# Spreading the edge-sort unpacking over the layer-2 aggregation loop, and reordering expert matmuls and outputs in the GAT edge pipeline

A Trainium2 kernel in raw Bass, reviewed for correctness before it was run.

## The reference

~~~python
import numpy as np
import jax
import jax.numpy as jnp
def _softmax(x, axis=-1):
    return jax.nn.softmax(x, axis=axis)
def _gelu(x):
    return jax.nn.gelu(x, approximate=True)
def _silu(x):
    return jax.nn.silu(x)
def _sigmoid(x):
    return jax.nn.sigmoid(x)
def _layernorm(x, axis=-1, eps=1e-05):
    m = jnp.mean(x, axis=axis, keepdims=True)
    v = jnp.var(x, axis=axis, keepdims=True)
    return (x - m) / jnp.sqrt(v + eps)
def _scatter_add(tgt, idx, src, axis=0):
    return tgt.at[idx].add(src)
def _segment_sum(src, seg, n):
    return jax.ops.segment_sum(src, seg, n)
kernel_name = 'mk_gnn_ffn_d1_gnn_r8_c5cccf'
def setup_inputs(seed: int=0):
    np.random.seed(seed)
    _w = jnp.asarray
    def _rec_inputs():
        import jax
        import jax.numpy as jnp
        _gk = jax.random.key(seed)
        x = 0.0002542 + 0.9999 * jax.random.normal(jax.random.fold_in(_gk, 1), (6250, 256), jnp.float32)
        src = jax.random.randint(jax.random.fold_in(_gk, 2), (100000,), 0, 6250, jnp.int32)
        dst = jnp.minimum((6250 * jax.random.uniform(jax.random.fold_in(_gk, 3), (100000,)) ** 2.0).astype(jnp.int32), 49999)
        _o = jnp.argsort(dst, stable=True)
        src = src[_o]
        dst = dst[_o]
        return (x, src, dst)
    x, src, dst = _rec_inputs()
    def _L0_gnn_setup():
        import jax, jax.numpy as jnp
        import numpy as np
        N_NODES = 6250
        def _gcn_layer(src, dst, h, W, b):
            ones = jnp.ones(src.shape[0], dtype=h.dtype)
            deg_out = jnp.clip(jax.ops.segment_sum(ones, src, num_segments=N_NODES), 1.0)
            deg_in = jnp.clip(jax.ops.segment_sum(ones, dst, num_segments=N_NODES), 1.0)
            h = h * (deg_out ** (-0.5))[:, None]
            msg = h[src]
            agg = jax.ops.segment_sum(msg, dst, num_segments=N_NODES)
            agg = agg * (deg_in ** (-0.5))[:, None]
            return agg @ W + b
        key = jax.random.key(seed)
        k = jax.random.split(key, 7)
        E = 200000
        in_dim, hid_dim, out_dim = (256, 256, 256)
        src = jax.random.randint(k[0], (E,), 0, N_NODES)
        dst = jax.random.randint(k[1], (E,), 0, N_NODES)
        emb = jax.random.normal(k[2], (N_NODES, in_dim), dtype=jnp.float32)
        W1 = jax.random.normal(k[3], (in_dim, hid_dim), dtype=jnp.float32) * (1.0 / np.sqrt(in_dim))
        b1 = jnp.zeros((hid_dim,), dtype=jnp.float32)
        W2 = jax.random.normal(k[4], (hid_dim, out_dim), dtype=jnp.float32) * (1.0 / np.sqrt(hid_dim))
        b2 = jnp.zeros((out_dim,), dtype=jnp.float32)
        return {'src': src, 'dst': dst, 'emb': emb, 'W1': W1, 'b1': b1, 'W2': W2, 'b2': b2}
    _L0_gnn_all = _L0_gnn_setup()
    _L0_gnn_in = {k: v for k, v in _L0_gnn_all.items() if k in ('W1', 'b1', 'W2', 'b2')}
    del _L0_gnn_all
    def _L0_ffn_setup():
        import jax, jax.numpy as jnp
        import numpy as np
        B, N, D = (16, 512, 256)
        NUM_EXPERTS, TOP_K, HEADS = (4, 2, 4)
        N_EDGES = 131072
        LN_EPS = 1e-05
        def _layernorm(x, g, b):
            mu = x.mean(-1, keepdims=True)
            var = ((x - mu) ** 2).mean(-1, keepdims=True)
            return (x - mu) * jax.lax.rsqrt(var + LN_EPS) * g + b
        def _forward(x, edge_index, W_gat, att_src, att_dst, b_gat, ln_gamma, ln_beta, W1, b1, W2, b2):
            Bc, Nc, Dc = x.shape
            M = Bc * Nc
            x_flat = x.reshape(M, Dc)
            h = (x_flat @ W_gat).reshape(M, HEADS, NUM_EXPERTS)
            loops = jnp.arange(M, dtype=edge_index.dtype)
            src = jnp.concatenate([edge_index[0], loops])
            dst = jnp.concatenate([edge_index[1], loops])
            a_src = (h * att_src).sum(-1)
            a_dst = (h * att_dst).sum(-1)
            e = jax.nn.leaky_relu(a_src[src] + a_dst[dst], negative_slope=0.2)
            e_max = jax.ops.segment_max(e, dst, num_segments=M)
            ee = jnp.exp(e - e_max[dst])
            denom = jax.ops.segment_sum(ee, dst, num_segments=M)
            alpha = ee / (denom[dst] + 1e-16)
            msg = h[src] * alpha[:, :, None]
            agg = jax.ops.segment_sum(msg, dst, num_segments=M).reshape(M, HEADS * NUM_EXPERTS) + b_gat
            scores = _layernorm(agg, ln_gamma, ln_beta).reshape(M, HEADS, NUM_EXPERTS).mean(1)
            scores = scores.reshape(Bc, Nc, NUM_EXPERTS)
            topk_s, topk_i = jax.lax.top_k(scores, TOP_K)
            w = jax.nn.softmax(topk_s, axis=-1)
            out = jnp.zeros_like(x)
            for ei in range(NUM_EXPERTS):
                g = jnp.where(topk_i == ei, w, 0.0).sum(-1)
                hh = jax.nn.gelu(x @ W1[ei] + b1[ei], approximate=False)
                out = out + g[..., None] * (hh @ W2[ei] + b2[ei])
            return out
        key = jax.random.key(seed)
        ks = jax.random.split(key, 8)
        s = 0.05
        return {'x': jax.random.normal(ks[0], (B, N, D), jnp.float32), 'W_gat': jax.random.normal(ks[1], (D, HEADS * NUM_EXPERTS), jnp.float32) * s, 'att_src': jax.random.normal(ks[2], (HEADS, NUM_EXPERTS), jnp.float32) * s, 'att_dst': jax.random.normal(ks[3], (HEADS, NUM_EXPERTS), jnp.float32) * s, 'b_gat': jnp.zeros((HEADS * NUM_EXPERTS,), jnp.float32), 'ln_gamma': jnp.ones((HEADS * NUM_EXPERTS,), jnp.float32), 'ln_beta': jnp.zeros((HEADS * NUM_EXPERTS,), jnp.float32), 'W1': jax.random.normal(ks[4], (NUM_EXPERTS, D, 2 * D), jnp.float32) * s, 'b1': jnp.zeros((NUM_EXPERTS, 2 * D), jnp.float32), 'W2': jax.random.normal(ks[5], (NUM_EXPERTS, 2 * D, D), jnp.float32) * s, 'b2': jnp.zeros((NUM_EXPERTS, D), jnp.float32), 'edge_index': jax.random.randint(ks[6], (2, N_EDGES), 0, B * N, jnp.int32)}
    _L0_ffn_all = _L0_ffn_setup()
    _L0_ffn_in = {k: v for k, v in _L0_ffn_all.items() if k in ('W_gat', 'att_src', 'att_dst', 'b_gat', 'ln_gamma', 'ln_beta', 'W1', 'b1', 'W2', 'b2', 'edge_index')}
    del _L0_ffn_all
    return {'x': x, 'src': src, 'dst': dst, 'L0_gnn_W1': _L0_gnn_in['W1'], 'L0_gnn_b1': _L0_gnn_in['b1'], 'L0_gnn_W2': _L0_gnn_in['W2'], 'L0_gnn_b2': _L0_gnn_in['b2'], 'L0_ffn_W_gat': _L0_ffn_in['W_gat'], 'L0_ffn_att_src': _L0_ffn_in['att_src'], 'L0_ffn_att_dst': _L0_ffn_in['att_dst'], 'L0_ffn_b_gat': _L0_ffn_in['b_gat'], 'L0_ffn_ln_gamma': _L0_ffn_in['ln_gamma'], 'L0_ffn_ln_beta': _L0_ffn_in['ln_beta'], 'L0_ffn_W1': _L0_ffn_in['W1'], 'L0_ffn_b1': _L0_ffn_in['b1'], 'L0_ffn_W2': _L0_ffn_in['W2'], 'L0_ffn_b2': _L0_ffn_in['b2'], 'L0_ffn_edge_index': _L0_ffn_in['edge_index']}
def reference(x, src, dst, L0_gnn_W1, L0_gnn_b1, L0_gnn_W2, L0_gnn_b2, L0_ffn_W_gat, L0_ffn_att_src, L0_ffn_att_dst, L0_ffn_b_gat, L0_ffn_ln_gamma, L0_ffn_ln_beta, L0_ffn_W1, L0_ffn_b1, L0_ffn_W2, L0_ffn_b2, L0_ffn_edge_index):
    import jax
    import jax.numpy as jnp
    def _L0_gnn_ref(src, dst, emb, W1, b1, W2, b2):
        import jax, jax.numpy as jnp
        import numpy as np
        N_NODES = 6250
        def _gcn_layer(src, dst, h, W, b):
            ones = jnp.ones(src.shape[0], dtype=h.dtype)
            deg_out = jnp.clip(jax.ops.segment_sum(ones, src, num_segments=N_NODES), 1.0)
            deg_in = jnp.clip(jax.ops.segment_sum(ones, dst, num_segments=N_NODES), 1.0)
            h = h * (deg_out ** (-0.5))[:, None]
            msg = h[src]
            agg = jax.ops.segment_sum(msg, dst, num_segments=N_NODES)
            agg = agg * (deg_in ** (-0.5))[:, None]
            return agg @ W + b
        h = _gcn_layer(src, dst, emb, W1, b1)
        h = jax.nn.relu(h)
        h = _gcn_layer(src, dst, h, W2, b2)
        return h
    def _L0_ffn_ref(x, W_gat, att_src, att_dst, b_gat, ln_gamma, ln_beta, W1, b1, W2, b2, edge_index):
        import jax, jax.numpy as jnp
        import numpy as np
        B, N, D = (16, 512, 256)
        NUM_EXPERTS, TOP_K, HEADS = (4, 2, 4)
        N_EDGES = 131072
        LN_EPS = 1e-05
        def _layernorm(x, g, b):
            mu = x.mean(-1, keepdims=True)
            var = ((x - mu) ** 2).mean(-1, keepdims=True)
            return (x - mu) * jax.lax.rsqrt(var + LN_EPS) * g + b
        def _forward(x, edge_index, W_gat, att_src, att_dst, b_gat, ln_gamma, ln_beta, W1, b1, W2, b2):
            Bc, Nc, Dc = x.shape
            M = Bc * Nc
            x_flat = x.reshape(M, Dc)
            h = (x_flat @ W_gat).reshape(M, HEADS, NUM_EXPERTS)
            loops = jnp.arange(M, dtype=edge_index.dtype)
            src = jnp.concatenate([edge_index[0], loops])
            dst = jnp.concatenate([edge_index[1], loops])
            a_src = (h * att_src).sum(-1)
            a_dst = (h * att_dst).sum(-1)
            e = jax.nn.leaky_relu(a_src[src] + a_dst[dst], negative_slope=0.2)
            e_max = jax.ops.segment_max(e, dst, num_segments=M)
            ee = jnp.exp(e - e_max[dst])
            denom = jax.ops.segment_sum(ee, dst, num_segments=M)
            alpha = ee / (denom[dst] + 1e-16)
            msg = h[src] * alpha[:, :, None]
            agg = jax.ops.segment_sum(msg, dst, num_segments=M).reshape(M, HEADS * NUM_EXPERTS) + b_gat
            scores = _layernorm(agg, ln_gamma, ln_beta).reshape(M, HEADS, NUM_EXPERTS).mean(1)
            scores = scores.reshape(Bc, Nc, NUM_EXPERTS)
            topk_s, topk_i = jax.lax.top_k(scores, TOP_K)
            w = jax.nn.softmax(topk_s, axis=-1)
            out = jnp.zeros_like(x)
            for ei in range(NUM_EXPERTS):
                g = jnp.where(topk_i == ei, w, 0.0).sum(-1)
                hh = jax.nn.gelu(x @ W1[ei] + b1[ei], approximate=False)
                out = out + g[..., None] * (hh @ W2[ei] + b2[ei])
            return out
        return _forward(x, edge_index, W_gat, att_src, att_dst, b_gat, ln_gamma, ln_beta, W1, b1, W2, b2)
    x = x + _L0_gnn_ref(src, dst, _layernorm(x, axis=-1), L0_gnn_W1, L0_gnn_b1, L0_gnn_W2, L0_gnn_b2)
    x = x + _L0_ffn_ref(_layernorm(x, axis=-1)[None], L0_ffn_W_gat, L0_ffn_att_src, L0_ffn_att_dst, L0_ffn_b_gat, L0_ffn_ln_gamma, L0_ffn_ln_beta, L0_ffn_W1, L0_ffn_b1, L0_ffn_W2, L0_ffn_b2, L0_ffn_edge_index)[0]
    return x
_drawn_inputs = setup_inputs
def setup_inputs(seed=0):
    import zlib
    import numpy as np
    out = dict(_drawn_inputs(seed))
    spreads = {'L0_gnn_b1': (0.0, 0.1),
     'L0_gnn_b2': (0.0, 0.1),
     'L0_ffn_b_gat': (0.0, 0.1),
     'L0_ffn_ln_gamma': (1.0, 0.2),
     'L0_ffn_ln_beta': (0.0, 0.1),
     'L0_ffn_b1': (0.0, 0.1),
     'L0_ffn_b2': (0.0, 0.1)}
    factors = {'L0_ffn_att_dst': 7.678}
    for name, (base, spread) in spreads.items():
        noise = np.random.default_rng([zlib.crc32(name.encode()), seed]).standard_normal(out[name].shape)
        drawn = base * np.exp(spread * noise) if base else spread * noise
        out[name] = jnp.asarray(drawn.astype(out[name].dtype))
    for name, factor in factors.items():
        out[name] = (out[name] * factor).astype(out[name].dtype)
    return out
~~~

## The kernel before

This version passed the check below.

Parts that the change does not touch are left out, as marked.

~~~python
import concourse.bass as bass
from concourse import mybir
from contextlib import ExitStack
F32, BF16, I32 = mybir.dt.float32, mybir.dt.bfloat16, mybir.dt.int32
ALU = mybir.AluOpType
ACT = mybir.ActivationFunctionType
AX = mybir.AxisListType.X
RMAX = bass.bass_isa.ReduceOp.max
P = 128
N = 6250
D = 256
DC = D // P
NT = (N + P - 1) // P
NFULL = N // P
NREST = N - NFULL * P
E = 100000
ET = (E + P - 1) // P
EFULL = E // P
EREST = E - EFULL * P
GT = 4
SETS = 4
NG = -(-ET // GT)
NG += -NG % SETS
NGP = NG + 1
HT = 16
WIN = P
AGGC = N + WIN + (-(N + WIN)) % P
EF = 131072
FT = EF // P
HEADS, NE = 4, 4
HE = HEADS * NE
HID = 512
FC = HID // P
PIECES = 3
VAL = HE + HEADS
BT = 4
FG = FT // BT
ST = 2
TT = ST * BT
FSTEPS = FT // TT
FI = -(-(2 * NT) // SETS)
IDLE = FI * SETS - 2 * NT
FM = FI * SETS * ST
KEEP = NT - NT // 4 * 3
NOUT = NT - KEEP
BITS = 13
WORD = 0x40000000
EPS = 1e-5
WIDE = 16.0
NEG = -1.0e30
CAP = 32.0
def program(nc, x, src, src_rest, dst, dst_rest, w1, b1, w2, b2, w_gat, att_src, att_dst, b_gat,
            ln_gamma, ln_beta, ew1, eb1, ew2, eb2, esrc, edst, out):
    table1 = nc.dram_tensor("table1", (NT * P, D), F32).ap()
    table2 = nc.dram_tensor("table2", (NT * P, D), F32).ap()
    node_tab = nc.dram_tensor("node_tab", (NT * P, VAL), F32).ap()
    dest_tab = nc.dram_tensor("dest_tab", (AGGC, PIECES * 2 * HEADS), BF16).ap()
    yx_dram = nc.dram_tensor("yx_dram", (NT, P, (NE + 1) * D), F32).ap()
    with ExitStack() as top:
        def sb(name, shape, dt=F32, ctx=top):
            return ctx.enter_context(nc.sbuf_tensor(name, shape, dt))
# ... lines 62 to 138 left out
def semaphores(nc, c):
    mine = []
    def sem(name):
        mine.append(nc.alloc_semaphore(name))
# ... lines 143 to 148 left out
class Sorter:
    COL = FT.bit_length() - 1
    ROW = P.bit_length() - 1
    LEVELS = COL + ROW
    BLK = FT // P
    CHANGES = 2 * ROW + 1
# ... lines 155 to 160 left out
    def vector_steps(self, dve):
# ... lines 162 to 168 left out
        def exchange(j):
# ... lines 170 to 176 left out
            wait()
        def negate(*parts):
            nonlocal count
            for part, by in parts:
                last = v.tensor_scalar(part, part, by, None, ALU.mult)
            last.then_inc(self.stage_done, 1)
# ... lines 183 to 198 left out
        for level in range(1, self.COL + 1):
            for j in reversed(range(level)):
                exchange(j)
                yield
            if level < self.COL - 1:
                negate((flips(key[cur], level), -1.0))
# ... lines 205 to 207 left out
        for level in range(self.COL + 1, self.LEVELS + 1):
# ... lines 209 to 213 left out
            if level < self.LEVELS:
                negate((row_bits(4, 1 << (level - 1 - self.COL))[:, :, 1:3, :], -1.0))
            else:
                negate((row_bits(2, P // 2)[:, :, 1, :], -1.0))
            for j in reversed(range(shift, level)):
                exchange(j - self.COL if j >= self.COL else j - shift + self.ROW)
                yield
            change()
            for j in reversed(range(shift)):
                exchange(j)
                yield
        change()
        self.result = key[cur]
    def transposes(self, pe, n):
        src = self.key[self.source(n)]
        pe.wait_ge(self.ready, n + 1)
        for r in range(self.BLK):
# ... lines 231 to 233 left out
            if r % half == half - 1:
                last.then_inc(self.turned, 1)
    def before(self, n):
        exchanges = self.COL * (self.COL + 1) // 2
        for c in range(1, n + 1):
            level = self.COL + 1 + (c - 1) // 2
            exchanges += level - self.ROW if c % 2 else self.ROW
        return exchanges
    def source(self, n):
        return (self.before(n) + n) % 2
def prologue(g, src, src_rest, dst, dst_rest, ws, bs, esrc, edst):
    nc, x_sb, iota, ident = g["nc"], g["x_sb"], g["iota"], g["ident"]
    src_f, dst_i, rel, dst_left = g["src_f"], g["dst_i"], g["rel"], g["dst_left"]
    with ExitStack() as c:
        def sb(name, shape, dt=F32):
            return c.enter_context(nc.sbuf_tensor(name, shape, dt))
        sem = semaphores(nc, c)
        EC = NG * GT
# ... lines 252 to 260 left out
        edst_i = g["ed"]["rel"][:, :].bitcast(I32)
        ones = sb("ones", [1, P])
        row_f = sb("row_f", [1, NG])
        iota_t = sb("iota_t", [P, P, HT], BF16)
        oh_lo = [sb(f"oh_lo{s}", [P, P, HT], BF16) for s in range(2)]
# ... lines 266 to 274 left out
        ps_deg = c.enter_context(nc.psum_tensor("ps_deg", [P, 512], F32))
        ps_win = c.enter_context(nc.psum_tensor("ps_win", [P, 512], F32))
        names = ("fill", "src", "dst", "fedges", "x", "w", "iota", "iota2", "ch", "keys", "win", "oh", "used",
                 "sum", "mean", "var", "sd", "deg", "sdeg", "ab", "ta", "tv", "tst", "far", "farall")
        S = {n: sem("s_" + n) for n in names}
        b = c.enter_context(nc.Block())
        NH = EC // HT
        TS = 7
        assert NH * HT == EC and NH % 2 == 1 and NT % TS == 0
        @b.sync
        def _(sp):
# ... lines 286 to 304 left out
        def _(pool):
            nc.gpsimd.iota(iota[:, :], pattern=[[1, P]], base=0, channel_multiplier=0,
                           allow_small_or_imprecise_dtypes=True).then_inc(S["iota"], 1)
            nc.gpsimd.iota(g["tile_base"][:, :], pattern=[[P, NT]], base=0, channel_multiplier=0,
                           allow_small_or_imprecise_dtypes=True).then_inc(S["iota2"], 1)
            nc.gpsimd.iota(row_no[:, :], pattern=[[0, 1]], base=0, channel_multiplier=1,
                           allow_small_or_imprecise_dtypes=True).then_inc(S["iota2"], 1)
            nc.gpsimd.memset(ident[:, :], 0.0).then_inc(S["iota2"], 1)
            pool.wait_ge(S["iota2"], 3)
# ... lines 314 to 319 left out
        def _(dve):
            v = nc.vector
            step = Chain(dve, S["ch"])
            v.memset(x_sb[:, NFULL, :], 0.0)
            v.memset(src_i[:, EFULL:EC], -1)
            v.memset(dst_i[:, EFULL:EC], -1).then_inc(S["fill"], 1)
            v.memset(zero[:, :], 0.0)
            v.memset(ones[:, :], 1.0)
            v.memset(rel[:, EC:NGP * GT], -1.0)
            v.memset(g["dst_hi"][:, EC:NGP * GT], -1.0)
# ... lines 330 to 352 left out
            dve.wait_ge(S["used"], NH + 2)
            step(v.tensor_scalar(g["rs_out"][:, :], ps_deg[:, 0:NT], 1.0, None, ALU.max))
            dve.sem_inc(S["deg"], 1)
            dve.wait_ge(S["sdeg"], 1)
# ... lines 357 to 365 left out
            step(v.tensor_copy(dst_left[:, :], dst_i[:, :]))
            step(v.tensor_copy(row_f[:, :], dst_left[0:1, 0:EC:GT]))
            dve.sem_inc(S["keys"], 1)
            dve.wait_ge(S["win"], 1)
            step(v.tensor_tensor(rel[:, 0:EC].rearrange("p (g t) -> p g t", t=GT),
                                 dst_left[:, :].rearrange("p (g t) -> p g t", t=GT),
                                 ps_win[:, 0:NG].unsqueeze(2).to_broadcast([P, NG, GT]), ALU.subtract))
            mark_left(v, step, rel[:, 0:EC], dst_left[:, :], tmp[:, :], far[:, :], far_max[:, 0:1])
            dve.sem_inc(S["far"], 1)
# ... lines 375 to 390 left out
        def _(act):
            A = nc.scalar
# ... lines 393 to 422 left out
        def _(pe):
            pe.wait_ge(S["ch"], 1)
            nc.tensor.matmul(ps_deg[:, 0:NT], zero[:, :], zero[:, 0:NT], start=True, stop=False,
                             skip_group_check=True).then_inc(S["used"], 2)
            def count(n, s):
                pe.wait_ge(S["oh"], n + 1)
                for t in range(HT):
                    last = nc.tensor.matmul(ps_deg[:, 0:NT], oh_lo[s][:, :, t], oh_hi[s][:, :, t],
                                            start=False, stop=False, skip_group_check=True)
                last.then_inc(S["used"], 1)
            with pe.Fori(0, NH // 2) as i:
# ... lines 434 to 436 left out
            pe.wait_ge(S["keys"], 1)
            nc.tensor.matmul(ps_win[:, 0:NG], ones[:, :], row_f[:, :], start=True, stop=True).then_inc(S["win"], 1)
def aggregate(g, layer):
    nc, agg, iota = g["nc"], g["agg"], g["iota"]
    table = g["table1"] if layer == 1 else g["table2"]
    rel, src_f, dst_i, dst_left = g["rel"], g["src_f"], g["dst_i"], g["dst_left"]
    hist = layer == 1
    with ExitStack() as c:
        def sb(name, shape, dt=F32):
            return c.enter_context(nc.sbuf_tensor(f"{name}_{layer}", shape, dt))
# ... lines 447 to 457 left out
        ps = [c.enter_context(nc.psum_tensor(f"ps_agg{s}_{layer}", [P, 512], F32)) for s in range(SETS)]
        ps_deg = c.enter_context(nc.psum_tensor(f"ps_in_{layer}", [P, 512], F32))
# ... lines 460 to 466 left out
        l_idx, l_gath, l_oh, l_sum, l_add, l_ch = (sem(f"left_{n}") for n in ("idx", "gath", "oh", "sum", "add", "ch"))
        s_deg, s_sdeg = sem("s_deg"), sem("s_sdeg")
        sorting = layer == 2
        if sorting:
            ed = g["ed"]
            sorter = Sorter(nc, g["key"], g["odd"], lambda n: c.enter_context(nc.psum_tensor(n, [P, 512], F32)),
                            sem, g["ident"])
            far_max = sb("far_max_e", [P, 2])
            row_f = sb("row_fe", [1, FG])
            ones = sb("ones_e", [1, P])
            s_row, s_win, s_far, s_all, s_tail = sem("e_row"), sem("e_win"), sem("e_far"), sem("e_all"), sem("e_tail")
            PER_ITER = 4
        b = c.enter_context(nc.Block())
        @b.scalar
        def _(act):
            with act.Fori(0, NG // SETS) as i:
                for s in range(SETS):
                    act.wait_ge(summed, i * SETS + s + 1)
                    nc.scalar.activation(idx[s][:, :], src_f[:, bass.ds(i * (SETS * GT) + s * GT, GT)],
                                         ACT.Copy).then_inc(idx_ready, 1)
            if hist:
                act.wait_ge(s_deg, 1)
                nc.scalar.activation(left_rel[:, 0:GT], zero[:, 0:GT], ACT.Sqrt)
                nc.scalar.activation(g["dst_hi"][:, 0:NT], g["rs_in"][:, :], ACT.Sqrt).then_inc(s_sdeg, 1)
            left = act.value_load(g["left_i"][0:1, 0:1], min_val=0, max_val=1)
            with act.If(left > 0):
                with act.Fori(0, NG) as k:
                    act.wait_ge(l_sum, k * NT + 1)
                    nc.scalar.activation(idx[0][:, :], src_f[:, bass.ds(k * GT, GT)], ACT.Copy).then_inc(l_idx, 1)
            act.sem_inc(l_ch, 1)
        @b.gpsimd
        def _(pool):
            def gathers(s, done):
                for t in range(GT):
                    nc.gpsimd.indirect_dma_start(msg[s][:, t, :], None, table,
                                                 bass.IndirectOffsetOnAxis(ap=idx[s][:, t:t + 1], axis=0)
                                                 ).then_inc(done, 16)
            with pool.Fori(0, NG // SETS) as i:
                for s in range(SETS):
                    pool.wait_ge(idx_ready, i * SETS + s + 1)
                    pool.nop(nofuse=True)
                    gathers(s, gathered[s])
            if sorting:
                pool.wait_ge(s_far, 1)
                nc.gpsimd.partition_all_reduce(far_max[:, 1:2], far_max[:, 0:1], P, RMAX).then_inc(s_all, 1)
            left = pool.value_load(g["left_i"][0:1, 0:1], min_val=0, max_val=1)
            with pool.If(left > 0):
                with pool.Fori(0, NG) as k:
                    pool.wait_ge(l_idx, k + 1)
                    pool.nop(nofuse=True)
                    gathers(0, l_gath)
            pool.sem_inc(l_ch, 1)
        @b.vector
        def _(dve):
            v = nc.vector
            v.memset(zero[:, :], 0.0).then_inc(zeroed, 1)
            v.memset(agg[:, :, :], 0.0).then_inc(chain, 1)
            def unpack(dve, v):
                step = Chain(dve, s_tail)
                word = sorter.result[:, :].bitcast(I32).rearrange("q (r p) -> q p r", p=P)
                spare = g["key"][0] if sorter.result is g["key"][1] else g["key"][1]
                spare_i = spare[:, :].bitcast(I32)
                by_tile = lambda a: a.rearrange("q (p r) -> q p r", p=P)
                step(v.tensor_single_scalar(by_tile(ed["src_i"][:, :]), word, (1 << BITS) - 1, op=ALU.bitwise_and))
                step(v.tensor_scalar(by_tile(spare_i), word, BITS, (1 << BITS) - 1, ALU.arith_shift_right, ALU.bitwise_and))
                step(v.tensor_copy(ed["left"][:, :], spare_i))
                step(v.tensor_scalar(row_f[:, :], ed["left"][0:1, 0:FT:BT], float(N), None, ALU.min))
                step(v.tensor_copy(ed["win_i"][:, :], row_f[:, :]))
                step(v.memset(ones[:, :], 1.0))
                dve.sem_inc(s_row, 1)
                dve.wait_ge(s_win, 1)
                step(v.tensor_tensor(ed["rel"][:, :].rearrange("p (g t) -> p g t", t=BT),
                                     ed["left"][:, :].rearrange("p (g t) -> p g t", t=BT),
                                     ps_deg[:, 0:FG].unsqueeze(2).to_broadcast([P, FG, BT]), ALU.subtract))
                mark_left(v, step, ed["rel"][:, :], ed["left"][:, :], spare[:, :], sorter.result[:, :],
                          far_max[:, 0:1], FM * BT)
                dve.sem_inc(s_far, 1)
                dve.wait_ge(s_all, 1)
                step(v.tensor_copy(ed["left_i"][:, :], far_max[:, 1:2]))
            def onehots(k, s):
                for t in range(GT):
                    last = v.tensor_scalar(oh[s][:, t, :], iota[:, 0:WIN], rel[:, bass.ds(k * GT + t, 1)], None, ALU.is_equal)
                if hist:
                    for t in range(GT):
                        v.tensor_scalar(oh_lo[s][:, t, :], g["iota_bf"][:, :], g["dst_lo"][:, bass.ds(k * GT + t, 1)],
                                        None, ALU.is_equal)
                    last = v.tensor_tensor(oh_hi[s][:, :, :], iota[:, 0:NT].unsqueeze(1).to_broadcast([P, GT, NT]),
                                           g["dst_hi"][:, bass.ds(k * GT, GT)].unsqueeze(2).to_broadcast([P, GT, NT]),
                                           ALU.is_equal)
                last.then_inc(oh_ready, 1)
# ... lines 557 to 563 left out
                    w = dve.value_load(dst_i[0:1, bass.ds(k * GT, 1)], min_val=0, max_val=N - 1)
                    win = agg[:, :, bass.ds(w, WIN)]
                    v.tensor_tensor(win, win, ps[s][:, 0:D].rearrange("p (c n) -> p c n", c=DC),
                                    ALU.add).then_inc(chain, 1)
            onehots(0, 0)
            if not sorting:
                with dve.Fori(0, NG // SETS) as i:
                    iteration(i)
            else:
                steps = sorter.vector_steps(dve)
                for i in range(NG // SETS):
                    iteration(i)
                    for _ in range(PER_ITER):
                        next(steps, None)
                unpack(dve, v)
            if hist:
                v.tensor_scalar(g["rs_in"][:, :], ps_deg[:, 0:NT], 1.0, None, ALU.max).then_inc(s_deg, 1)
                dve.wait_ge(s_sdeg, 1)
                v.reciprocal(g["rs_in"][:, :], g["dst_hi"][:, 0:NT]).then_inc(s_deg, 1)
            left = dve.value_load(g["left_i"][0:1, 0:1], min_val=0, max_val=1)
            with dve.If(left > 0):
                dve.wait_ge(chain, NG + 1)
                with dve.Fori(0, NG) as k:
                    with dve.Fori(0, NT) as t:
                        n = k * NT + t
                        dve.wait_ge(l_add, n + 1)
                        v.tensor_scalar(left_rel[:, :], dst_left[:, bass.ds(k * GT, GT)],
# ... lines 591 to 602 left out
        def _(pe):
            t_ = nc.tensor
            pe.wait_ge(zeroed, 1)
            t_.matmul(ps_deg[:, 0:NT], zero[:, :], zero[:, 0:NT], start=True, stop=False,
                      skip_group_check=True).then_inc(summed, SETS)
            def sums(s):
                for h in range(DC):
                    for t in range(GT):
                        last = t_.matmul(ps[s][:, h * WIN:(h + 1) * WIN], msg[s][:, t, h * P:(h + 1) * P], oh[s][:, t, :],
                                         start=(t == 0), stop=(t == GT - 1), skip_group_check=True)
                return last
            def iteration(i):
                for s in range(SETS):
                    k = i * SETS + s
                    pe.wait_ge(oh_ready, k + 1)
                    if hist:
                        for t in range(GT):
                            t_.matmul(ps_deg[:, 0:NT], oh_lo[s][:, t, :], oh_hi[s][:, t, :], start=False, stop=False,
                                      skip_group_check=True)
                    pe.wait_ge(gathered[s], (i + 1) * (16 * GT))
                    sums(s).then_inc(summed, 1)
            if not sorting:
                with pe.Fori(0, NG // SETS) as i:
                    iteration(i)
            else:
                turn = 0
                for i in range(NG // SETS):
                    iteration(i)
                    while turn < sorter.CHANGES and sorter.before(turn) <= (i + 1) * PER_ITER - 1:
                        sorter.transposes(pe, turn)
                        turn += 1
                assert turn == sorter.CHANGES
                pe.wait_ge(s_row, 1)
                t_.matmul(ps_deg[:, 0:FG], ones[:, :], row_f[:, :], start=True, stop=True,
                          skip_group_check=True).then_inc(s_win, 1)
            left = pe.value_load(g["left_i"][0:1, 0:1], min_val=0, max_val=1)
            pe.sem_inc(l_sum, 1)
            pe.sem_inc(l_add, 1)
            with pe.If(left > 0):
                with pe.Fori(0, NG) as k:
                    pe.wait_ge(l_gath, (k + 1) * (16 * GT))
                    pe.nop(nofuse=True)
                    with pe.Fori(0, NT) as t:
                        pe.wait_ge(l_oh, (k * NT + t) * 2 + 2)
                        sums(0).then_inc(l_sum, 1)
            pe.sem_inc(l_ch, 1)
def transform(g):
    nc, agg, x_sb = g["nc"], g["agg"], g["x_sb"]
    w, bias = g["w"][0], g["b"][0]
    B = 4
    R = 14
    TS = 7
    assert NT % TS == 0 and R % TS == 0
    with ExitStack() as c:
        sem = semaphores(nc, c)
        lin = c.enter_context(nc.sbuf_tensor("lin", [P, B, D], F32))
        hid = c.enter_context(nc.sbuf_tensor("hid", [P, R, D], F32))
        ps = [c.enter_context(nc.psum_tensor(f"ps_lin{s}", [P, 512], F32)) for s in range(B)]
# ... lines 661 to 698 left out
def finish_nodes(g, node, node_tab, dest_tab, yx_dram, w_gat, att_src, att_dst, expert, expert_in):
# ... lines 700 to 702 left out
    B = 4
    TB = 7
    NB = NT // TB
    assert NB * TB == NT
    with ExitStack() as c:
        def sb(name, shape, dt=F32):
            return c.enter_context(nc.sbuf_tensor(name, shape, dt))
# ... lines 710 to 727 left out
        ps_x = [c.enter_context(nc.psum_tensor(f"ps_x{s}", [P, 512], F32)) for s in range(B)]
        ps_t = [c.enter_context(nc.psum_tensor(f"ps_t{s}", [P, 512], F32)) for s in range(2)]
        ps_h = [c.enter_context(nc.psum_tensor(f"ps_h{s}", [P, 512], F32)) for s in range(2)]
        S = {n: sem("n_" + n) for n in
# ... lines 732 to 789 left out
        def _(dve):
            v = nc.vector
            step = Chain(dve, S["ch"])
            v.memset(spare[:, :], 0.0)
            def features(k):
# ... lines 795 to 858 left out
        def _(act):
            A = nc.scalar
# ... lines 861 to 877 left out
        def _(pe):
            mm = nc.tensor.matmul
            def project(u):
                pe.wait_ge(S["xt"], u + 1)
                k, i = divmod(u, TB)
                if i == 0 and k >= 2:
                    pe.wait_ge(S["hc"], k - 1)
                for c_ in range(DC):
                    last = mm(ps_h[k % 2][:, i * HE:(i + 1) * HE], xt[:, c_, u * P:(u + 1) * P], wg[:, c_, :],
                              start=(c_ == 0), stop=(c_ == DC - 1), skip_group_check=True)
                if i == TB - 1:
                    last.then_inc(S["h"], 1)
# ... lines 890 to 912 left out
def own_guards(nc, node, ident, iota, tile_base, ed, node_tab, dest_tab):
    as_, ad, top = node["as_"], node["ad"], node["top"]
    with ExitStack() as c:
        def sb(name, shape, dt=F32):
            return c.enter_context(nc.sbuf_tensor(name, shape, dt))
# ... lines 918 to 929 left out
        ps = [c.enter_context(nc.psum_tensor(f"ps_g{h}", [P, 512], F32)) for h in range(HEADS)]
        ps_m = c.enter_context(nc.psum_tensor("ps_gm", [P, 512], F32))
# ... lines 932 to 949 left out
        def _(pool):
            def gather(k, L):
                pool.wait_ge(L["idx"], k + 1)
                pool.nop(nofuse=True)
                for t in range(BT):
                    nc.gpsimd.indirect_dma_start(rows[:, t, :], None, node_tab, bass.IndirectOffsetOnAxis(
# ... lines 956 to 976 left out
        def _(dve):
            v = nc.vector
            step = Chain(dve, g_ch)
            def terms(k, L):
                dve.wait_ge(L["gath"], (k + 1) * (16 * BT))
# ... lines 982 to 999 left out
            with cond(dve):
# ... lines 1001 to 1004 left out
                L = loops[0]
                with dve.Fori(0, FG) as k:
                    terms(k, L)
                    v.tensor_copy(rel[:, :], ed["rel"][:, bass.ds(k * BT, BT)]).then_inc(L["rel"], 1)
                    w = dve.value_load(ed["win_i"][0:1, bass.ds(k, 1)], min_val=0, max_val=N)
                    maximum(k, L, k, w)
                with left(dve):
                    L = loops[1]
                    with dve.Fori(0, FG) as k:
                        terms(k, L)
                        dve.nop(nofuse=True)
                        with dve.Fori(0, NT) as t:
                            v.tensor_scalar(rel[:, :], ed["left"][:, bass.ds(k * BT, BT)], tile_base[:, bass.ds(t, 1)],
# ... lines 1018 to 1033 left out
        def _(pe):
# ... lines 1035 to 1042 left out
            with cond(pe):
                with pe.Fori(0, FG) as k:
                    maximum(k, loops[0])
                with left(pe):
                    with pe.Fori(0, FG) as k:
                        with pe.Fori(0, NT) as t:
                            maximum(k * NT + t, loops[1])
# ... lines 1050 to 1061 left out
def gat_edges(nc, xt, node, ident, iota_bf, tile_base, ed, node_tab, dest_tab, yx_dram,
              b_gat, ln_gamma, ln_beta, expert, out):
    with ExitStack() as c:
        def sb(name, shape, dt=F32, ctx=c):
            return ctx.enter_context(nc.sbuf_tensor(name, shape, dt))
        def pb(name, ctx=c):
            return ctx.enter_context(nc.psum_tensor(name, [P, 512], F32))
        def sem(name, ctx=c):
            return ctx.enter_context(nc.semaphore(name))
        sums = sb("sums", [PIECES * VAL, AGGC])
        y_keep = sb("y_keep", [P, KEEP, NE * D])
        with ExitStack() as m:
            w1, w2, b1, b2 = (expert[n] for n in ("w1", "w2", "b1", "b2"))
            EP = 2
            W = PIECES * 2 * HEADS
# ... lines 1077 to 1090 left out
            ps_t = m.enter_context(nc.psum_tensor("ps_et", [P, TT * P], BF16))
# ... lines 1092 to 1095 left out
            S = {n: sem("e_" + n, m) for n in
# ... lines 1097 to 1117 left out
            L = {n: sem("l_" + n, m) for n in
# ... lines 1119 to 1143 left out
            def _(pool):
                with pool.Fori(0, FI) as i:
                    for s in range(SETS):
                        pool.wait_ge(S["idx"], i * SETS + s + 1)
                        pool.nop(nofuse=True)
                        gathers(s, gath[s])
                left = pool.value_load(ed["left_i"][0:1, 0:1], min_val=0, max_val=1)
                with pool.If(left > 0):
                    with pool.Fori(0, FSTEPS) as k:
                        pool.wait_ge(L["idx"], k + 1)
                        pool.nop(nofuse=True)
                        gathers(0, L["gath"])
            @b.scalar
            def _(act):
                A = nc.scalar
# ... lines 1159 to 1179 left out
                def body(i, last=False):
                    for s in range(SETS):
                        j = i * SETS + s
                        if not last or s + 3 < SETS:
                            act.wait_ge(S["row"], j + 1)
                            act.wait_ge(S["ad"], j + SETS)
                            stage(j + 3, (s + 3) % SETS, S["idx"])
                            windows(j + 3, (s + 3) % SETS)
                        if not last or s < SETS - IDLE:
                            for p in range(EP):
                                gelu(j * EP + p, (s * EP + p) % NE)
                        if not last or s + 2 < SETS:
                            turned(j + 2, (s + 2) % SETS)
                        if not last or s + 1 < SETS:
                            weights(j + 1, (s + 1) % SETS)
                for j in range(3):
# ... lines 1196 to 1200 left out
                with act.Fori(0, FI - 1) as i:
                    body(i)
                body(FI - 1, last=True)
                left = act.value_load(ed["left_i"][0:1, 0:1], min_val=0, max_val=1)
                with act.If(left > 0):
# ... lines 1206 to 1215 left out
            def _(dve):
# ... lines 1217 to 1257 left out
                def evacuate(j, s):
                    dve.wait_ge(S["used"], j + SETS + 1)
                    for g in range(ST):
# ... lines 1261 to 1264 left out
                        v.tensor_tensor(to, to, ps_sum[s % 2][0:PIECES * VAL, g * WIN:(g + 1) * WIN],
                                        ALU.add).then_inc(S["ev"], 1)
                def output(n, e, tile=None):
                    dve.wait_ge(S["ymm"], n + 3)
                    if tile is None:
                        dve.wait_ge(S["yfree"], n + 1)
                        to = y_sb[:, e, :]
                    else:
                        to = y_keep[:, bass.ds(tile - NOUT, 1), e * D:(e + 1) * D].rearrange("p a d -> p (a d)")
                    v.tensor_tensor(to, ps_y[e % 2][:, 0:D], b2[:, e, :], ALU.add).then_inc(S["y"], 1)
                def step_exponents(i, j, s):
                    dve.wait_ge(gath[s], (i + 1) * (16 * TT))
                    dve.wait_ge(S["ad"], j + SETS + 1)
                    exponents(s, S["zch"], j, S["z"])
                def body(i, first=False, last=False, keep=False):
                    for s in range(SETS):
                        j = i * SETS + s
                        dve.wait_ge(S["e"], j + 1)
                        dve.wait_ge(S["used"], j + SETS - 1)
                        weighted(s, S["vch"], j, S["row"], S["val"])
                        if not last or s + 3 < SETS:
                            onehots(j + 3, (s + 3) % SETS)
                        if not first or s > 0:
                            evacuate(j - 1, (s - 1) % SETS)
                            if not last or s - 1 < SETS - IDLE:
                                tile = i * (SETS * EP // NE) + (s - 1) * EP // NE
                                for p in range(EP):
                                    output((j - 1) * EP + p, ((s - 1) * EP + p) % NE,
                                           tile if keep and s > 0 or keep == 2 else None)
                        if not last or s + 1 < SETS:
                            step_exponents(i if s + 1 < SETS else i + 1, j + 1, (s + 1) % SETS)
                for j in range(3):
                    onehots(j, j)
                step_exponents(0, 0, 0)
                body(0, first=True)
                KI = NOUT // (SETS * EP // NE)
                with dve.Fori(1, KI) as i:
                    body(i)
                body(KI, keep=1)
                with dve.Fori(KI + 1, FI - 1) as i:
                    body(i, keep=2)
                dve.wait_ge(S["yfree"], NOUT * NE + NE)
                body(FI - 1, last=True, keep=2)
                evacuate(FI * SETS - 1, SETS - 1)
                left = dve.value_load(ed["left_i"][0:1, 0:1], min_val=0, max_val=1)
# ... lines 1310 to 1336 left out
            def _(pe):
# ... lines 1338 to 1347 left out
                def destinations(s, half, done):
                    for t in range(TT):
                        last = mm(ps_ad[:, t * W:(t + 1) * W], oh_t[half][:, t, :], win[s][:, t // BT, :],
                                  start=True, stop=True, skip_group_check=True)
                    last.then_inc(done, 1)
                def add_up(s, half, done):
                    for t in range(TT):
                        g = t // BT
                        last = mm(ps_sum[half][0:PIECES * VAL, g * WIN:(g + 1) * WIN],
                                  piece[half][:, t, :, :].rearrange("p c v -> p (c v)"), oh[s][:, t, :],
                                  start=(t % BT == 0), stop=(t % BT == BT - 1), skip_group_check=True)
                    last.then_inc(done, 1)
                def step_turn(j, s):
# ... lines 1361 to 1368 left out
                def step_sums(j, s):
                    pe.wait_ge(S["val"], j + 1)
                    pe.wait_ge(S["ev"], j * ST + ST)
                    add_up(s, s % 2, S["used"])
                def up(tile, n, e):
                    pe.wait_ge(S["hh"], n + 1)
                    for f in range(FC):
                        for h in range(DC):
                            last = mm(ps_h[e % 2][:, f * P:(f + 1) * P], w1[:, h, e, f * P:(f + 1) * P],
                                      xt[:, h, bass.ds(tile * P, P)], start=(h == 0), stop=(h == DC - 1), skip_group_check=True)
                    last.then_inc(S["h"], 1)
                def down(n, e):
                    pe.wait_ge(S["hh"], n + 3)
                    pe.wait_ge(S["y"], n + 1)
                    for f in range(FC):
                        last = mm(ps_y[e % 2][:, 0:D], hid[e % 2][:, f, :], w2[:, e, f, :], start=(f == 0),
                                  stop=(f == FC - 1), skip_group_check=True)
                    last.then_inc(S["ymm"], 1)
                def body(i, first=False, last=False):
                    for s in range(SETS):
                        j = i * SETS + s
                        if not last or s < SETS - IDLE:
                            for p in range(EP):
                                up(i * (SETS * EP // NE) + s * EP // NE, j * EP + p, (s * EP + p) % NE)
                        if not last or s + 2 < SETS:
                            step_turn(j + 2, (s + 2) % SETS)
                        if not last or s + 1 < SETS:
                            step_destinations(i if s + 1 < SETS else i + 1, j + 1, (s + 1) % SETS)
                        if (not first or s > 0) and (not last or s - 1 < SETS - IDLE):
                            for p in range(EP):
                                down((j - 1) * EP + p, ((s - 1) * EP + p) % NE)
                        step_sums(j, s)
                pe.wait_ge(S["id"], 1)
                step_turn(0, 0)
                step_turn(1, 1)
                step_destinations(0, 0, 0)
                body(0, first=True)
                with pe.Fori(1, FI - 1) as i:
                    body(i)
                body(FI - 1, last=True)
                left = pe.value_load(ed["left_i"][0:1, 0:1], min_val=0, max_val=1)
                with pe.If(left > 0):
                    with pe.Fori(0, FSTEPS) as k:
# ... lines 1412 to 1421 left out
def route(nc, c, sb, pb, sem, sums, xt, y_keep, w1, node, ident, yx_dram, b_gat, ln_gamma, ln_beta, out):
    TG = 3
    F = 3
    Q = NOUT // TG
    QI = 2 * F
    S = sb("S", [P, NT, VAL])
# ... lines 1428 to 1435 left out
    x_keep = w1[:, :, :, :].rearrange("p c e f -> p (c e f)")[:, 0:KEEP * D].rearrange("p (a d) -> p a d", d=D)
    assert F * TG * (NE + 1) * D <= DC * AGGC and Q * TG == NOUT and Q % QI == 0 and KEEP == Q + 1
    yx = xt[:, :, :].rearrange("p c n -> p (c n)")[:, 0:F * TG * (NE + 1) * D].rearrange("p (a d) -> p a d", d=(NE + 1) * D)
    PV = PIECES * VAL
    PB = 512 // PV
# ... lines 1441 to 1484 left out
    def _(pe):
        for t in range(NT):
            last = nc.tensor.transpose(ps[t // PB][:, (t % PB) * PV:(t % PB + 1) * PV], sums[:, t * P:(t + 1) * P],
                                       ident[0:PV, 0:PV])
            if t % PB == PB - 1 or t == NT - 1:
                last.then_inc(r_tr, 1)
    @b.vector
    def _(dve):
        v = nc.vector
        step = Chain(dve, r_ch)
        for i, bank in enumerate(ps):
            n = min(PB, NT - i * PB)
# ... lines 1497 to 1527 left out
        for e in range(NE):
            for o in range(NE):
                if o == e:
                    continue
                step(v.tensor_tensor(gt[:, :, 0], sc[:, :, o], sc[:, :, e], ALU.is_ge if o < e else ALU.is_gt))
                step(v.tensor_tensor(cnt[:, :, e], cnt[:, :, e], gt[:, :, 0], ALU.add))
        step(v.tensor_scalar(cnt[:, :, :], cnt[:, :, :], 2.0, None, ALU.is_lt))
# ... lines 1535 to 1565 left out
_OUTS = [((N, D), "float32")]
def kernel(**inputs):
# ... lines 1568 to 1588 left out
    for name, v in arrays.items():
        v = _np.ascontiguousarray(v)
        ins[f"in_{name}"] = v
        args.append(nc.dram_tensor(f"in_{name}", v.shape, _mybir.dt.from_np(v.dtype), kind="ExternalInput").ap())
    for i, (shape, dtype) in enumerate(_OUTS):
        args.append(nc.dram_tensor(f"out_{i}", shape, _mybir.dt.from_np(_np.dtype(dtype)), kind="ExternalOutput").ap())
# ... lines 1595 to 1598 left out
~~~

## The change

The tail of the edge sort used to run on VectorE after the whole second aggregation loop, with a round trip to TensorE and another to GpSimd. It becomes a three-part generator whose first two parts are slotted into iterations after the sort has ended, with the window-broadcast matmul placed between them, so that these latencies hide behind remaining gather work. In the GAT edge loop, VectorE computes the next step's exponents before it evacuates expert outputs. TensorE alternates `up` and `down` matmuls so that each pair waits for the same gelu.

~~~diff
--- before.py
+++ after.py
@@ -475,8 +475,10 @@
             row_f = sb("row_fe", [1, FG])
             ones = sb("ones_e", [1, P])
             s_row, s_win, s_far, s_all, s_tail = sem("e_row"), sem("e_win"), sem("e_far"), sem("e_all"), sem("e_tail")
             PER_ITER = 4
+            UNPACK = -(-(sorter.before(sorter.CHANGES - 1) + 1) // PER_ITER)
+            assert UNPACK + 2 < NG // SETS
         b = c.enter_context(nc.Block())
         @b.scalar
         def _(act):
             with act.Fori(0, NG // SETS) as i:
@@ -520,10 +522,9 @@
         def _(dve):
             v = nc.vector
             v.memset(zero[:, :], 0.0).then_inc(zeroed, 1)
             v.memset(agg[:, :, :], 0.0).then_inc(chain, 1)
-            def unpack(dve, v):
-                step = Chain(dve, s_tail)
+            def unpack(step):
                 word = sorter.result[:, :].bitcast(I32).rearrange("q (r p) -> q p r", p=P)
                 spare = g["key"][0] if sorter.result is g["key"][1] else g["key"][1]
                 spare_i = spare[:, :].bitcast(I32)
                 by_tile = lambda a: a.rearrange("q (p r) -> q p r", p=P)
@@ -533,15 +534,17 @@
                 step(v.tensor_scalar(row_f[:, :], ed["left"][0:1, 0:FT:BT], float(N), None, ALU.min))
                 step(v.tensor_copy(ed["win_i"][:, :], row_f[:, :]))
                 step(v.memset(ones[:, :], 1.0))
                 dve.sem_inc(s_row, 1)
+                yield
                 dve.wait_ge(s_win, 1)
                 step(v.tensor_tensor(ed["rel"][:, :].rearrange("p (g t) -> p g t", t=BT),
                                      ed["left"][:, :].rearrange("p (g t) -> p g t", t=BT),
                                      ps_deg[:, 0:FG].unsqueeze(2).to_broadcast([P, FG, BT]), ALU.subtract))
                 mark_left(v, step, ed["rel"][:, :], ed["left"][:, :], spare[:, :], sorter.result[:, :],
                           far_max[:, 0:1], FM * BT)
                 dve.sem_inc(s_far, 1)
+                yield
                 dve.wait_ge(s_all, 1)
                 step(v.tensor_copy(ed["left_i"][:, :], far_max[:, 1:2]))
             def onehots(k, s):
                 for t in range(GT):
@@ -572,11 +575,17 @@
             else:
                 steps = sorter.vector_steps(dve)
                 for i in range(NG // SETS):
                     iteration(i)
-                    for _ in range(PER_ITER):
-                        next(steps, None)
-                unpack(dve, v)
+                    if i < UNPACK:
+                        for _ in range(PER_ITER):
+                            next(steps, None)
+                    elif i == UNPACK:
+                        parts = unpack(Chain(dve, s_tail))
+                        next(parts)
+                    elif i == UNPACK + 2:
+                        next(parts)
+                next(parts, None)
             if hist:
                 v.tensor_scalar(g["rs_in"][:, :], ps_deg[:, 0:NT], 1.0, None, ALU.max).then_inc(s_deg, 1)
                 dve.wait_ge(s_sdeg, 1)
                 v.reciprocal(g["rs_in"][:, :], g["dst_hi"][:, 0:NT]).then_inc(s_deg, 1)
@@ -630,12 +639,13 @@
                     iteration(i)
                     while turn < sorter.CHANGES and sorter.before(turn) <= (i + 1) * PER_ITER - 1:
                         sorter.transposes(pe, turn)
                         turn += 1
+                    if i == UNPACK + 1:
+                        pe.wait_ge(s_row, 1)
+                        t_.matmul(ps_deg[:, 0:FG], ones[:, :], row_f[:, :], start=True, stop=True,
+                                  skip_group_check=True).then_inc(s_win, 1)
                 assert turn == sorter.CHANGES
-                pe.wait_ge(s_row, 1)
-                t_.matmul(ps_deg[:, 0:FG], ones[:, :], row_f[:, :], start=True, stop=True,
-                          skip_group_check=True).then_inc(s_win, 1)
             left = pe.value_load(g["left_i"][0:1, 0:1], min_val=0, max_val=1)
             pe.sem_inc(l_sum, 1)
             pe.sem_inc(l_add, 1)
             with pe.If(left > 0):
@@ -1285,15 +1295,15 @@
                         if not last or s + 3 < SETS:
                             onehots(j + 3, (s + 3) % SETS)
                         if not first or s > 0:
                             evacuate(j - 1, (s - 1) % SETS)
-                            if not last or s - 1 < SETS - IDLE:
-                                tile = i * (SETS * EP // NE) + (s - 1) * EP // NE
-                                for p in range(EP):
-                                    output((j - 1) * EP + p, ((s - 1) * EP + p) % NE,
-                                           tile if keep and s > 0 or keep == 2 else None)
                         if not last or s + 1 < SETS:
                             step_exponents(i if s + 1 < SETS else i + 1, j + 1, (s + 1) % SETS)
+                        if (not first or s > 0) and (not last or s - 1 < SETS - IDLE):
+                            tile = i * (SETS * EP // NE) + (s - 1) * EP // NE
+                            for p in range(EP):
+                                output((j - 1) * EP + p, ((s - 1) * EP + p) % NE,
+                                       tile if keep and s > 0 or keep == 2 else None)
                 for j in range(3):
                     onehots(j, j)
                 step_exponents(0, 0, 0)
                 body(0, first=True)
@@ -1386,18 +1396,17 @@
                     last.then_inc(S["ymm"], 1)
                 def body(i, first=False, last=False):
                     for s in range(SETS):
                         j = i * SETS + s
-                        if not last or s < SETS - IDLE:
-                            for p in range(EP):
+                        for p in range(EP):
+                            if not last or s < SETS - IDLE:
                                 up(i * (SETS * EP // NE) + s * EP // NE, j * EP + p, (s * EP + p) % NE)
+                            if (not first or s > 0) and (not last or s - 1 < SETS - IDLE):
+                                down((j - 1) * EP + p, ((s - 1) * EP + p) % NE)
                         if not last or s + 2 < SETS:
                             step_turn(j + 2, (s + 2) % SETS)
                         if not last or s + 1 < SETS:
                             step_destinations(i if s + 1 < SETS else i + 1, j + 1, (s + 1) % SETS)
-                        if (not first or s > 0) and (not last or s - 1 < SETS - IDLE):
-                            for p in range(EP):
-                                down((j - 1) * EP + p, ((s - 1) * EP + p) % NE)
                         step_sums(j, s)
                 pe.wait_ge(S["id"], 1)
                 step_turn(0, 0)
                 step_turn(1, 1)
~~~

## The check

The check is the build for the chip, then a run in the instruction-level simulator with its race detector on. The run must end, and the outputs must be finite and agree with the reference within bounds. The ways it can end:

A. it passes
B. a data race: two accesses to the same memory (SBUF, PSUM or DRAM) that nothing orders, a PSUM bank conflict among them
C. a semaphore race: a wait that different increments can meet, or an increment or clear that is not ordered with a wait and can change what the wait sees
D. deadlock or hang: instructions wait on each other for ever, whether the build finds the cycle, the simulator stops, or the run times out
E. NaN or inf turns up in an output or on the way
F. wrong values: finite, but they differ from the reference by more than the check allows
G. a read of memory that was never written or still holds another tile's data, or an access out of bounds
H. the build refuses the kernel: no space, an operand or instruction that the hardware rules do not allow, or a check of the builder such as low-precision accumulation
I. the chip stops the program with an error

## The review, before the run

**Sort end against unpack start.** `before(14)` = 55 + (11+…+17) = 153 exchanges. The generator therefore yields 153 times, and the 154th `next` runs the last `change()` and sets `self.result`. `UNPACK` = ceil(154/4) = 39, and the assert holds (41 < 49). Iterations 0..38 issue 156 `next` calls, so `result` exists before `unpack` is first advanced at i = 39. TensorE issues transpose turn 14 at the first i with 153 <= 4(i+1)-1, which is i = 38, the iteration where VectorE waits for it. `assert turn == sorter.CHANGES` still holds.

**Read of `sorter.result`.** The first unpack step follows iteration 39. That iteration waits for sums that depend on one-hots issued after the last `change()`. The old version had the same kind of ordering with more iterations between. `spare` is the key that the last transposes read, and VectorE has already consumed their output.

**`s_row`, `s_win`, `ps_deg`.**
- VectorE posts `s_row` after iteration 39. TensorE waits for it after iteration 40, and VectorE waits for `s_win` after iteration 41.
- VectorE's iteration 39 needs only TensorE's iteration 39, and its iterations 40 and 41 come after the post. There is no cycle.
- `ps_deg` is a whole bank. With `hist` false, nothing else touches it after the zero matmul. The PSUM page's bank × quadrant collision rule is met, because VectorE reads it only after `s_win` and TensorE never writes it again in this layer.
- `row_f` and `ones` are stepped through `Chain` before `dve.sem_inc(s_row, 1)` and are not rewritten.

**`s_far`, `s_all`.** GpSimd waits for `s_far` after its gather loop, and VectorE waits for `s_all` after its own loop. The gathers never depend on `s_all`. An earlier `s_far` only lets the reduction run while the last sums proceed, and `far_max` has no other writer. `next(parts, None)` runs the third part and absorbs StopIteration.

**Early writes to `ed[...]`.** These now overlap nine iterations that read `rel`, `dst_i` and `src_f`. Visible uses show separate entries with different widths (1024 columns against 784 or 788). Their allocation is in omitted lines.

**TensorE order in `gat_edges`.** With j the step:
- `up(2j+p)` waits for `hh >= 2j+p+1`. `down(2j-2+p)` waits for `hh >= (2j-2+p)+3`, the same value, so the pairing adds no new gelu dependency.
- `down` also needs `y >= n+1`, meaning output n-2 in VectorE step j-1.
- That output now follows `step_exponents(j)`, which needs destinations(j) from TensorE step j-1. This is already in the past.
- `up(2j+1)`, turn(j+2) and destinations(j+1) now sit behind those waits, and all of the waits resolve in step j-1.

**Within one step.** TensorE's up, down, turn and destinations need only step j-1. Exponents(j+1) needs destinations(j+1), weights(j+1) needs the exponents, outputs need the downs, and sums(j) needs `weighted(j)`. The graph is acyclic.

**Buffers.** `hid` read after write is covered by `hh >= n+3`. `ps_y` reuse is covered by `y >= n+1`, its read by `ymm >= n+3`, and `y_sb` by `yfree`. None of these thresholds changed. Each of the counters `y`, `ymm`, `h` and `hh` is still raised in order of n.

**Edges of the loop.** FI = 25 and IDLE = 2. The first body skips down and output only at s = 0. The last body has up at s = 0, 1 and down and output at s = 0, 1, 2. Both engines reach n = 0..195, which is 49·4. The `tile` and `keep` expressions are unchanged.

**Numerics.** Each result is formed by the same operations, and the order of every accumulation is unchanged.

The place that deserves the least trust is the moved `down` between the two `up` calls, together with the omitted waits of `gelu` and `step_destinations`. Under the visible counts it closes.

Chances: A 89%, B 4%, C 1%, D 3%, E 0.5%, F 1%, G 0.5%, H 0.5%, I 0.5%.
Forecast: A

## The result

The version passed the check.

## Why

The passing run is the only run shown of the new version. The version before it also passed. No run with a part left out is shown, so the reasons below come from the code, and the slips named are not run.

**The sort is finished before it is unpacked.** `before(14)` is 55 + 98 = 153 exchanges. The 154th `next(steps, None)` therefore runs the last `change()` and sets `self.result`. `UNPACK` is 39, and trips 0 to 38 make 39 · 4 = 156 calls. TensorE issues the last transposes at the first i with 153 <= 4(i + 1) - 1, which is i = 38, the trip that holds VectorE's 154th call. With `UNPACK` one lower, only 152 calls would precede `unpack`, and `self.result` would not be set yet.

**The `s_row` and `s_win` round trip.**
- VectorE posts `s_row` after iteration 39, and TensorE waits for it after iteration 40. TensorE's iteration 40 needs one-hots that VectorE issues after that post.
- VectorE waits for `s_win` after iteration 41. That iteration needs sums that TensorE issues after the window matmul.
- One slip would be to resume the generator without a trip between, right after VectorE's iteration 39. VectorE would then stand at `dve.wait_ge(s_win, 1)`, ahead of its iteration 40. The matmul that raises `s_win` stands on TensorE behind iteration 40, whose `pe.wait_ge(oh_ready, k + 1)` needs VectorE's iteration 40. Neither could move.

**`ps_deg`.** In layer 2 `hist` is false, so the count matmuls are not issued. In the visible code the bank sees only the zeroing matmul, the window matmul and one VectorE read behind `s_win`.

**The third part.** The final `next(parts, None)` runs the code after the second `yield` and takes the generator's end quietly. A bare `next(parts)` would raise StopIteration while the kernel is being built.

**`down` between the `up` calls.**
- In step j, `down` n = 2j - 2 + p waits for `hh` at n + 3 = 2j + p + 1. This is the value that `up` 2j + p waits for, so no later gelu is needed.
- Its `pe.wait_ge(S["y"], n + 1)` asks for output n - 2, if the two buffers `ps_y[e % 2]` start free; the first raises of `y` are in left-out lines. VectorE issues that output in step j - 1, after `step_exponents` for j, which needs destinations(j) from TensorE's step j - 1.
- The lag of one step is what keeps this open. Had TensorE issued the downs of step j itself there, they would wait for the outputs of j - 1. In the new order those stand on VectorE behind `step_exponents` for j + 1. That waits for destinations(j + 1), which stand on TensorE behind the downs.

**Accumulation.** `up` writes `ps_h` and `down` writes `ps_y`; their allocation is in left-out lines, and the helper `pb` makes tensors of 512 fp32 columns, one bank each. Each call closes its groups before the next begins. By "PSUM — Partial Sum Buffer" of the Trainium skill, a starting matmul clears accumulate bits only in its own bank, so alternating the calls cuts no sum short.

**Loop ends.** FI is 25 and IDLE is 2. `up`, `down` and `output` each cover n = 0 to 195, as before, in the same rising order.

**Not settled.** The waits in `gelu`, `step_turn` and `step_destinations`, part of VectorE's `iteration`, the starting values of `hh`, `y` and `ymm`, and the allocation of the `ed` tensors lie in left-out lines. The pass shows they suffice in this run but not which line bears the order. Whether these inputs take the `left` branches, and whether the change saves time, is not shown.

## On a chip

A simulator pass leaves the real timing open, both the gain sought and the overlap of engines on neighbouring PSUM banks. By the Trainium skill's page "PSUM — Partial Sum Buffer", two engines that meet in one bank and quadrant raise an error and may corrupt data; the visible waits keep TensorE and VectorE apart on `ps_deg` in layer 2 and order their turns on `ps_y`, while the waits of `gelu` on `ps_h` are in left-out lines. No chip run is shown.

## The review in hindsight

The forecast was right. Two steps decided it. The first was counting 153 exchanges against 156 calls and then placing `s_row`, the window matmul and `s_win` after iterations 39, 40 and 41. The second was tracing the moved `down`: output n - 2 belongs to VectorE step j - 1, so "all of the waits resolve in step j-1".

One real gap is small. The review says that "the order of every accumulation is unchanged" but does not say why alternating `up` and `down` leaves open accumulation groups intact. The answer was in the printed code: each call runs its groups from start to stop before returning.

## What to carry to other kernels

When work is moved from behind a loop into its trips, write down for each engine the trip after which it posts and the trip after which it waits, and check that no post stands behind something the waiter has yet to issue. When instructions are reordered on two engines at once, turn each semaphore threshold back into the step that satisfies it; in this kernel a lag of one whole step is what keeps the moved `down` out of a cycle. When matmul groups are interleaved, check that groups open at the same time do not share a bank and quadrant.
